# A change to a kernel

A Trainium2 kernel in Tile for eight cores. Each change is traced through the code before it is run; then its result is given, and at the end why.

## The inputs

From the reference program:

~~~python
kernel_name = 'mk_recurrent_d1_jaxref_r4_f56dfe'
_drawn_inputs = setup_float32
def setup_float32(seed: int=0):
    np.random.seed(seed)
    _w = jnp.asarray
    def _L0_attn_setup():
        import jax, jax.numpy as jnp
        import numpy as np
        HEADS = 16
        key = jax.random.key(0)
        ks = jax.random.split(key, 5)
        B, T, D = (2, 512, 512)
        s = 0.02
        return {'x': jax.random.normal(ks[0], (B, T, D), dtype=jnp.float32), 'Wq': jax.random.normal(ks[1], (D, D), dtype=jnp.float32) * s, 'Wk': jax.random.normal(ks[2], (D, D), dtype=jnp.float32) * s, 'Wv': jax.random.normal(ks[3], (D, D), dtype=jnp.float32) * s, 'Wo': jax.random.normal(ks[4], (D, D), dtype=jnp.float32) * s}
    _L0_attn_in = _L0_attn_setup()
    def _L0_ffn_setup():
        import jax, jax.numpy as jnp
        import numpy as np
        LN_EPS = 1e-05
        Q_EPS = 1e-05
        def ternary_quantize(w):
            scale = jnp.mean(jnp.abs(w))
            return jnp.clip(jnp.round(w / (scale + Q_EPS)), -1.0, 1.0)
        def layernorm(x, gamma, beta):
            mu = jnp.mean(x, axis=-1, keepdims=True)
            var = jnp.mean(jnp.square(x - mu), axis=-1, keepdims=True)
            return (x - mu) * jax.lax.rsqrt(var + LN_EPS) * gamma + beta
        key = jax.random.key(0)
        k_x, k_w = jax.random.split(key)
        B, S, D_IN, D_OUT = (4, 512, 512, 512)
        x = jax.random.normal(k_x, (B, S, D_IN), dtype=jnp.float32)
        std = np.sqrt(2.0 / D_OUT).astype(np.float32)
        weight = jax.random.normal(k_w, (D_OUT, D_IN), dtype=jnp.float32) * std
        bias = jnp.zeros((D_OUT,), dtype=jnp.float32)
        ln_gamma = jnp.ones((D_IN,), dtype=jnp.float32)
        ln_beta = jnp.zeros((D_IN,), dtype=jnp.float32)
        return {'x': x, 'weight': weight, 'bias': bias, 'ln_gamma': ln_gamma, 'ln_beta': ln_beta}
    _L0_ffn_in = _L0_ffn_setup()
    _d = {'L0_attn_x': _L0_attn_in['x'], 'L0_attn_Wq': _L0_attn_in['Wq'], 'L0_attn_Wk': _L0_attn_in['Wk'], 'L0_attn_Wv': _L0_attn_in['Wv'], 'L0_attn_Wo': _L0_attn_in['Wo'], 'L0_ffn_weight': _L0_ffn_in['weight'], 'L0_ffn_bias': _L0_ffn_in['bias'], 'L0_ffn_ln_gamma': _L0_ffn_in['ln_gamma'], 'L0_ffn_ln_beta': _L0_ffn_in['ln_beta']}
    _x0 = _d['L0_attn_x']
    _d['L0_attn_x'] = jax.random.normal(jax.random.fold_in(jax.random.key(0), 1), (2, 2048, 512), dtype=_x0.dtype)
    del _x0
    return _d
def setup_float32(seed=0):
    import zlib
    import numpy as np
    out = dict(_drawn_inputs(seed))
    spreads = {'L0_ffn_bias': (0.0, 0.8), 'L0_ffn_ln_gamma': (1.0, 0.6), 'L0_ffn_ln_beta': (0.0, 0.8)}
    factors = {'L0_attn_Wq': 8.0, 'L0_attn_Wk': 8.0}
    for name, (base, spread) in spreads.items():
        noise = np.random.default_rng([zlib.crc32(name.encode()), seed]).standard_normal(out[name].shape)
        drawn = base * np.exp(spread * noise) if base else spread * noise
        out[name] = jnp.asarray(drawn.astype(out[name].dtype))
    for name, factor in factors.items():
        out[name] = (out[name] * factor).astype(out[name].dtype)
    return out
def setup_inputs():
    return {k: jnp.asarray(v).astype(jnp.bfloat16) for k, v in setup_float32(0).items()}
~~~

## The kernel

This version passes the check below.

~~~python
from concourse import bass, mybir
from concourse.replica_groups import get_cc_xor_peer_info
ACT = mybir.ActivationFunctionType
OP = mybir.AluOpType
BF = mybir.dt.bfloat16
F32 = mybir.dt.float32
ENG = mybir.EngineType
N_CORES = 8
GROUPS = [list(range(N_CORES))]
T = 2048
D = 512
P = 128
NT = T // P
DH = 32
VW = 4 * DH
SCALE = 1.0 / (T ** 0.5)
EPS = 1e-5
CHUNKS = [(0, 256), (256, 512), (768, 512), (1280, 512), (1792, 256)]
OWN_TILES = [[0, 4], [1], [2], [3]]
W = 256
NS = T // W
def input_shard_spec():
    eight = ("core_a", "core_b", "hbm")
    return {
        "L0_attn_x": ("core_a", None, None),
        "L0_attn_Wq": (None, eight),
        "L0_attn_Wk": (None, eight),
        "L0_attn_Wv": (None, eight),
    }
def kernel(tc, ins, outs):
    nc = tc.nc
    x, out = ins["L0_attn_x"], outs[0]
    pid = nc.sync.partition_id()
    grp = nc.sync.snap(pid % 4)
    with (
        tc.sbuf_pool(name="const", bufs=1) as cst,
        tc.sbuf_pool(name="data", bufs=1) as dat,
        tc.sbuf_pool(name="work", bufs=2) as wrk,
        tc.sbuf_pool(name="probs", bufs=12) as prb,
        tc.sbuf_pool(name="hold", bufs=7) as hld,
        tc.psum_pool(name="ps_s", bufs=3) as ps_s,
        tc.psum_pool(name="ps_a", bufs=1) as ps_a,
        tc.psum_pool(name="ps_m", bufs=1) as ps_m,
    ):
        def bank(shape, dt, name):
            return ps_m.tile(shape, dt, name=name, tag="bank")
        def evac(on_act, dst, src):
            if on_act:
                nc.scalar.copy(dst, src)
            else:
                nc.vector.tensor_copy(dst, src)
        def own_of(i):
            k = next(k for k, m in enumerate(OWN_TILES) if i in m)
            r0 = sum(CHUNKS[m][1] // 4 for m in OWN_TILES[k] if m < i)
            return k, r0, CHUNKS[i][1] // 4
        xown = [dat.tile([P, D], BF, name=f"xown{k}") for k in range(4)]
        ends = x[:, :, :].rearrange("o (q r) d -> (o q) r d", r=256)[0:8:7, bass.ds(grp * 64, 64), :]
        nc.sync.dma_start(out=xown[0][:], in_=ends)
        for i in (1, 2, 3):
            t0, w = CHUNKS[i]
            src = x[0:1, t0:t0 + w, :][:, bass.ds(grp * P, P), :].rearrange("o p d -> (o p) d")
            nc.sync.dma_start(out=xown[i][:], in_=src)
        wsb = {}
        for name in ("Wk", "Wq", "Wv"):
            w = cst.tile([P, 4, 64], BF, name=f"w_{name}")
            nc.scalar.dma_start(out=w[:], in_=ins[f"L0_attn_{name}"][:, :].rearrange("(k p) c -> p k c", p=P))
            wsb[name] = w
        fw = cst.tile([P, 4, D], BF, name="fw")
        nc.sync.dma_start(out=fw[:], in_=ins["L0_ffn_weight"][:, :].rearrange("(k p) c -> p k c", p=P))
        wo = cst.tile([P, 4, D], BF, name="wo")
        gb = cst.tile([8, P], BF, name="gb")
        brow = cst.tile([1, D], BF, name="brow")
        def late_loads():
            nc.sync.dma_start(out=gb[0:4, :], in_=ins["L0_ffn_ln_gamma"][:].rearrange("(k p) -> k p", p=P))
            nc.sync.dma_start(out=gb[4:8, :], in_=ins["L0_ffn_ln_beta"][:].rearrange("(k p) -> k p", p=P))
            nc.sync.dma_start(out=brow[:], in_=ins["L0_ffn_bias"][:].rearrange("(o d) -> o d", o=1))
            nc.sync.dma_start(out=wo[:], in_=ins["L0_attn_Wo"][:, :].rearrange("(k p) c -> p k c", p=P))
        half = cst.tile([P, 4], F32, name="half")
        nc.gpsimd.memset(half[:], -0.5)
        idn = cst.tile([P, P], BF, name="idn")
        nc.gpsimd.memset(idn[:], 1.0)
        nc.gpsimd.affine_select(out=idn[:], in_=idn[:], pattern=[[-1, P]], base=0, channel_multiplier=1,
                                compare_op=OP.is_equal, fill=0.0)
        ones = cst.tile([1, P], BF, name="ones")
        nc.vector.memset(ones[:], 1.0)
        warm = cst.tile([1, 1], F32, name="warm")
        nc.scalar.activation(warm[:], half[0:1, 0:1], ACT.Exp)
        V = cst.tile([P, NT, VW], BF, name="V")
        fil = cst.tile([P, D], BF, name="fil")
        nc.vector.memset(fil[:], 0.0)
        ones_f = cst.tile([P, P], F32, name="ones_f")
        after = cst.tile([P, NT], BF, name="after")
        one = cst.tile([P, DH], BF, name="one")
        zero = cst.tile([P, D], BF, name="zero")
        vsum = cst.tile([P, NT], F32, name="vsum")
        def late_constants():
            nc.gpsimd.memset(ones_f[:], 1.0)
            nc.gpsimd.memset(one[:], 1.0)
            nc.gpsimd.memset(vsum[:], 0.0)
            nc.gpsimd.iota(after[:], pattern=[[-1, NT]], base=NT - 1, channel_multiplier=0,
                           allow_small_or_imprecise_dtypes=True)
        def spin(n):
            ps = bank([P, D], F32, "spin")
            for _ in range(n):
                nc.tensor.matmul(ps[:], lhsT=fil[:, 0:P], rhs=fil[:], start=True, stop=True)
        stt = [cst.tile([P, 6], F32, name=f"st{k}") for k in range(4)]
        mv = [cst.tile([P, 2], F32, name=f"mv{k}") for k in range(4)]
        rs = [cst.tile([P, 1], F32, name=f"rs{k}") for k in range(4)]
        xn = [dat.tile([P, D], BF, name=f"xn{k}") for k in range(4)]
        xoT = [dat.tile([P, 4, P], BF, name=f"xoT{k}") for k in range(4)]
        def stats(k):
            nc.vector.bn_stats(stt[k][:], xown[k][:])
            nc.vector.bn_aggr(mv[k][:], stt[k][:])
            nc.vector.tensor_scalar_add(rs[k][:], mv[k][:, 1:2], EPS)
            nc.gpsimd.tensor_tensor(rs[k][:], rs[k][:], half[:, 0:1], op=OP.pow)
        def norm(k):
            nc.vector.tensor_scalar(xn[k][:], xown[k][:], mv[k][:, 0:1], rs[k][:, 0:1], OP.subtract, OP.mult)
        def tr_own(k):
            tp = bank([P, 4, P], BF, "tp")
            for d in range(4):
                nc.tensor.transpose(tp[:, d, :], xn[k][:, d * P:(d + 1) * P], idn[:])
            yield 0.3
            evac(True, xoT[k][:], tp[:])
        def send(dst, src, **pattern):
            cc, sems = link
            sem = sems.pop(0)
            inc = cc.remote_dma_broadcast_einops(dst, src, remote_sem=sem, **pattern)
            cc.wait_inc(sem, inc, acquire=[dst])
        def gather(got, rows):
            cc, sems = link
            sem = sems.pop(0)
            for arm in tc.SwitchCoreId([ENG.Pool], n=128):
                rank = arm.logical % N_CORES
                to = [get_cc_xor_peer_info(arm.logical ^ rank ^ r, r, node_id_4=arm.node_id_4) for r in range(N_CORES)]
                if rank:
                    cc.remote_dma(got[rows, rank, :], got[rows, 0, :], remote_sem=sem, pid=to[rank].peer_pid,
                                  routing_id=to[rank].peer_routing_id, dma_engine_mask=to[rank].peer_dma_mask)
                else:
                    total = sum(bin(to[r].peer_dma_mask).count("1") for r in range(1, N_CORES))
                    cc.wait_inc(sem, total, acquire=[got[rows, :, :]])
        xg = [dat.tile([P, N_CORES, 4, w // 4], BF, name=f"xg{i}") for i, (t0, w) in enumerate(CHUNKS)]
        def share(i):
            k, r0, n = own_of(i)
            send(xg[i][:], xoT[k][:, :, r0:r0 + n], repeat="R p k f -> S p R k f")
        qT, kT = {}, {}
        def place(c):
            i = next(i for i, (t0, w) in enumerate(CHUNKS) if t0 <= c * W < t0 + w)
            n = CHUNKS[i][1] // 4
            return i, (c * W - CHUNKS[i][0]) // n, W // n
        def proj_kq(c, name, ps=None, on_act=False):
            i, g0, ng = place(c)
            if ps is None:
                ps = bank([P, W], F32, "proj")[:]
            pz = ps.rearrange("p (g f) -> p g f", g=ng)
            for k in range(4):
                for b in range(2):
                    nc.tensor.matmul(pz[64 * b:64 * b + 64, :, :], lhsT=wsb[name][:, k, :],
                                     rhs=xg[i][:, 4 * b + g0:4 * b + g0 + ng, k, :], start=k == 0, stop=k == 3,
                                     tile_position=(0, 64 * b), skip_group_check=True)
                yield W * 0.00055
            to = kT if name == "Wk" else qT
            to[c] = dat.tile([P, W], BF, name=f"{name}{c}")
            evac(on_act, to[c][:], ps)
        def proj_v(j):
            i, g0, ng = place(j // 2)
            per = ng // 2
            n = P // per
            ps = bank([P, 2, 64], F32, "vps")
            for b in range(2):
                for k in range(4):
                    for u in range(per):
                        g = g0 + (j % 2) * per + u
                        nc.tensor.matmul(ps[u * n:(u + 1) * n, b, :], lhsT=xg[i][:, 4 * b + g, k, :],
                                         rhs=wsb["Wv"][:, k, :], start=k == 0, stop=k == 3,
                                         tile_position=(0, u * n), skip_group_check=True)
                yield 0.16
            nc.vector.tensor_scalar_mul(V[:, j, :], ps[:].rearrange("p b e -> p (b e)"), 0.5)
        mine = [dat.tile([64, 2, w], BF, name=f"mine{i}") for i, (t0, w) in enumerate(CHUNKS)]
        acc, probs, held = {}, {}, {}
        def make_bins(c):
            full = [(j, 0, W) for j in range(2 * c)]
            bins = [[(2 * c, 0, W), (2 * c + 1, P, W - P)]]
            return bins + [full[k:k + 2] for k in range(0, len(full), 2)]
        BINS = [make_bins(c) for c in range(NS)]
        def scores(c, q):
            t0 = c * W
            b = BINS[c][q]
            sc = [ps_s.tile([P, 2, 512], F32, name="sc") for h in range(2)]
            at = 0
            for (j, off, n) in b:
                for g in range(4):
                    r = slice(32 * g, 32 * g + 32)
                    nc.tensor.matmul(sc[g % 2][:, g // 2, at:at + n], lhsT=kT[j // 2][r, j % 2 * P:(j % 2 + 1) * P],
                                     rhs=qT[c][r, off:off + n], start=True, stop=True,
                                     tile_position=(32 * g, 0))
                at += n
            for h in range(2):
                pt = prb.tile([P, 2, 512], BF, name="pt")
                nc.scalar.activation(pt[:, :, 0:at], sc[h][:, :, 0:at], ACT.Exp, scale=SCALE)
                at2 = 0
                for (j, off, n) in b:
                    if j * P >= t0:
                        d = pt[:, :, at2:at2 + P]
                        nc.gpsimd.affine_select(out=d, in_=d, pattern=[[0, 2], [1, P]], base=0,
                                                channel_multiplier=-1, compare_op=OP.is_ge, fill=1.0)
                    at2 += n
                probs[c, q, h] = pt
        def values(c, q):
            b = BINS[c][q]
            last = q == len(BINS[c]) - 1
            if q == 0:
                acc[c] = ps_a.tile([P, 2, W], F32, name="acc")
            ps = acc[c]
            if q == 0:
                for g in range(4):
                    nc.tensor.matmul(ps[32 * g:32 * g + 32, 1, :], lhsT=one[:],
                                     rhs=after[:, 2 * c:2 * c + 2].unsqueeze(2).broadcast_to([P, 2, P]),
                                     start=True, stop=False, tile_position=(0, 32 * g), skip_group_check=True)
            pts = [probs.pop((c, q, h)) for h in range(2)]
            at = 0
            for z, (j, off, n) in enumerate(b):
                for part in range(2):
                    for g in range(4):
                        nc.tensor.matmul(ps[32 * g:32 * g + 32, part, off:off + n],
                                         lhsT=one[:] if part else V[:, j, g * DH:(g + 1) * DH],
                                         rhs=pts[g % 2][:, g // 2, at:at + n], start=False,
                                         stop=last and z == len(b) - 1,
                                         tile_position=(0, 32 * g), skip_group_check=True)
                at += n
            if last:
                if c == NS - 1:
                    for a in range(2):
                        invert(c, acc[c], a)
                        normalise(c, acc[c], a)
                    swap(c)
                else:
                    held[c] = hld.tile([P, 2, W], F32, name="held")
                    nc.vector.tensor_copy(held[c][:], acc.pop(c)[:])
        recvs = [dat.tile([P, N_CORES, w // 4], BF, name=f"recv{i}") for i, (t0, w) in enumerate(CHUNKS)]
        gots = [dat.tile([P, N_CORES, D], BF, name=f"got{k}") for k in range(4)]
        rec = {}
        def invert(c, src, a):
            if a == 0:
                rec[c] = wrk.tile([P, W], F32, name="rec")
            t = slice(a * P, (a + 1) * P)
            nc.vector.reciprocal(rec[c][:, t], src[:, 1, t])
        def normalise(c, src, a):
            i = place(c)[0]
            at = c * W - CHUNKS[i][0] + a * P
            j = 2 * c + a
            for b in range(2):
                r = slice(64 * b, 64 * b + 64)
                nc.vector.scalar_tensor_tensor(mine[i][:, b, at:at + P], src[r, 0, a * P:(a + 1) * P], vsum[r, j:j + 1],
                                         rec[c][r, a * P:(a + 1) * P], op0=OP.add, op1=OP.mult)
        def swap(c):
            i = place(c)[0]
            t0, w = CHUNKS[i]
            if (c + 1) * W == t0 + w:
                send(recvs[i][0:64, :, :], mine[i][:].rearrange("p b (g f) -> p (b g) f", f=w // 4), rearrange="R p S f -> S p R f")
        def release(c):
            h = held.pop(c)
            invert(c, h, 0)
            yield None
            invert(c, h, 1)
            yield None
            i = place(c)[0]
            at = c * W - CHUNKS[i][0]
            o = h[:, 0, :].rearrange("p (a t) -> p a t", t=P)
            nc.gpsimd.tensor_tensor(o, o, vsum[:, 2 * c:2 * c + 2].unsqueeze(2).broadcast_to([P, 2, P]), OP.add)
            for b in range(2):
                r = slice(64 * b, 64 * b + 64)
                nc.gpsimd.tensor_tensor(mine[i][:, b, at:at + W], h[r, 0, :], rec[c][r, :], OP.mult)
            swap(c)
        def tile_sums():
            ps = bank([P, NT], F32, "vs")
            for m in range(NT - 1, 0, -1):
                for g in range(4):
                    nc.tensor.matmul(ps[32 * g:32 * g + 32, 0:m], lhsT=V[:, m, g * DH:(g + 1) * DH], rhs=one[:, 0:m],
                                     start=m == NT - 1, stop=m == 1, tile_position=(0, 32 * g), skip_group_check=True)
            yield 1.0
            nc.vector.tensor_copy(vsum[:, 0:NT - 1], ps[:, 0:NT - 1])
        wqT = cst.tile([P, 4, D], BF, name="wqT")
        wgT = cst.tile([P, 4, D], BF, name="wgT")
        gbT = cst.tile([P, 8], F32, name="gbT")
        betaB = cst.tile([P, 4, P], BF, name="betaB")
        bias2 = cst.tile([P, D], F32, name="bias2")
        wqn = cst.tile([P, 4, D], BF, name="wqn")
        tot = cst.tile([P, 1], F32, name="tot")
        cc2 = cst.tile([P, 4], F32, name="cc2")
        fwf = fw[:].rearrange("p k c -> p (k c)")
        def weight_sum():
            nc.scalar.activation(wqn[:].rearrange("p k c -> p (k c)"), fwf, ACT.Abs, accum_out=tot[:])
        def quantize():
            ps = bank([P, 1], F32, "totp")
            nc.tensor.matmul(ps[:], lhsT=ones_f[:], rhs=tot[:], start=True, stop=True)
            thr = cst.tile([P, 2], F32, name="thr")
            c = 0.5 / (D * D)
            nc.vector.tensor_scalar(thr[:, 0:1], ps[:], c, 0.5 * EPS, OP.mult, OP.add)
            nc.vector.tensor_scalar(thr[:, 1:2], ps[:], -c, -0.5 * EPS, OP.mult, OP.add)
            yield 0.2
            for k in range(4):
                lo = wrk.tile([P, D], BF, name="lo")
                nc.vector.tensor_scalar(lo[:], fw[:, k, :], thr[:, 1:2], None, OP.is_lt)
                nc.vector.scalar_tensor_tensor(wqn[:, k, :], fw[:, k, :], thr[:, 0:1], lo[:], op0=OP.is_gt, op1=OP.subtract)
                yield None
        def gate_terms():
            tg = bank([P, 8], BF, "tg")
            nc.tensor.transpose(tg[:], gb[:], idn[0:8, 0:8])
            yield 0.1
            nc.vector.tensor_copy(gbT[:], tg[:])
            nc.vector.tensor_copy(betaB[:], gbT[:, 4:8].unsqueeze(2).broadcast_to([P, 4, P]))
            den = cst.tile([P, 4], F32, name="den2")
            for k in range(4):
                nc.vector.tensor_scalar(den[:, k:k + 1], mv[k][:, 1:2], 1.0 + EPS, EPS * EPS, OP.mult, OP.add)
            nc.vector.reciprocal(den[:], den[:])
            for k in range(4):
                nc.vector.scalar_tensor_tensor(cc2[:, k:k + 1], mv[k][:, 1:2], EPS, den[:, k:k + 1],
                                               op0=OP.add, op1=OP.mult)
            root = cst.tile([P, 4], F32, name="root")
            nc.gpsimd.memset(root[:], 0.5)
            nc.gpsimd.tensor_tensor(cc2[:], cc2[:], root[:], op=OP.pow)
        def quant_tr(k):
            tp = bank([P, D], BF, "tp")
            for a in range(4):
                nc.tensor.transpose(tp[:, a * P:(a + 1) * P], wqn[:, a, k * P:(k + 1) * P], idn[:])
            yield 0.3
            nc.vector.tensor_copy(wqT[:, k, :], tp[:])
            nc.vector.tensor_scalar(wgT[:, k, :], wqT[:, k, :], gbT[:, k:k + 1], None, OP.mult)
        def gate_bias(z):
            cols = slice(z * 256, (z + 1) * 256)
            ps = bank([P, 256], F32, "bps")
            nc.tensor.matmul(ps[:], lhsT=ones[:], rhs=brow[:, cols], start=True, stop=False)
            for k in range(4):
                nc.tensor.matmul(ps[:], lhsT=betaB[:, k, :], rhs=wqT[:, k, cols], start=False, stop=k == 3)
            yield 0.5
            nc.vector.tensor_copy(bias2[:, cols], ps[:])
        gate = [cst.tile([P, D], F32, name=f"gate{k}") for k in range(4)]
        hs = {}
        def make_gate(a, z):
            cols = slice(z * 256, (z + 1) * 256)
            ps = bank([P, 256], F32, "hps")
            for k in range(4):
                nc.tensor.matmul(ps[:], lhsT=xoT[a][:, k, :], rhs=wgT[:, k, cols], start=k == 0, stop=k == 3)
            yield 0.5
            if z == 0:
                hs[a] = wrk.tile([P, D], F32, name="h")
            nc.vector.scalar_tensor_tensor(hs[a][:, cols], ps[:], cc2[:, a:a + 1], bias2[:, cols], op0=OP.mult, op1=OP.add)
            if z:
                th = wrk.tile([P, D], F32, name="th")
                nc.scalar.activation(th[:], hs[a][:], ACT.Tanh, scale=0.5)
                yield None
                yield None
                nc.vector.scalar_tensor_tensor(gate[a][:], th[:], 1.0, hs[a][:], op0=OP.add, op1=OP.mult)
        def deliver(i, z):
            t0, w = CHUNKS[i]
            own, r0, n = own_of(i)
            rows = slice(r0, r0 + n)
            cols = slice(z * 256, (z + 1) * 256)
            recv, got = recvs[i], gots[own]
            if z == 0:
                nc.vector.tensor_copy(recv[64:P, 0::2, :], recv[0:64, 1::2, :])
            ps = bank([P, 256], F32, "ops")
            for k in range(4):
                nc.tensor.matmul(ps[rows, :], lhsT=recv[:, 2 * k, :], rhs=wo[:, k, cols], start=k == 0, stop=k == 3,
                                 tile_position=(0, r0), skip_group_check=True)
            yield 0.5
            sg = wrk.tile([P, 256], F32, name="sg")
            nc.vector.tensor_tensor(sg[rows, :], ps[rows, :], gate[own][rows, cols], OP.mult)
            nc.vector.tensor_tensor(got[rows, 0, cols], sg[rows, :], xown[own][rows, cols], OP.add)
            if z == 0:
                return
            gather(got, rows)
            for b in range(2):
                dst = out[b, t0:t0 + w, :].rearrange("(g i) d -> i g d", g=4)
                nc.sync.dma_start(out=dst, in_=got[rows, 4 * b:4 * b + 4, :])
        order = [(c, q) for c in range(NS) for q in range(len(BINS[c]))]
        tasks, done, state = [], set(), {"now": 0, "cur": None}
        def task(at, name, f, *a):
            tasks.append((name, at, f, a))
        def start(t):
            tasks.remove(t)
            state["cur"] = (t[0], t[2](*t[3]))
        def piece():
            if state["cur"] is None:
                t = next((t for t in tasks if t[1] <= state["now"]), None)
                if t is None:
                    return
                start(t)
            name, gen = state["cur"]
            for cost in gen:
                if cost is None:
                    return
            done.add(name)
            state["cur"] = None
        def finished(name):
            while name not in done:
                if state["cur"] is None:
                    start(next(t for t in tasks if t[0] == name))
                piece()
        def run(*gens):
            for g in gens:
                for _ in g:
                    pass
        for j in (2, 3):
            task(0, f"v{j}", proj_v, j)
        for n in ("Wk", "Wq"):
            task(1, f"{n}2", proj_kq, 2, n)
        for j in (4, 5):
            task(1, f"v{j}", proj_v, j)
        for c in (3, 4):
            for n in ("Wk", "Wq"):
                task(3, f"{n}{c}", proj_kq, c, n)
        for j in (6, 7, 8, 9):
            task(4, f"v{j}", proj_v, j)
        for c in (5, 6):
            for n in ("Wk", "Wq"):
                task(6, f"{n}{c}", proj_kq, c, n)
        for j in range(10, 16):
            task(7, f"v{j}", proj_v, j)
        task(8, "sums", tile_sums)
        task(8, "gt", gate_terms)
        task(9, "s0", release, 0)
        task(9, "qz", quantize)
        task(10, "s1", release, 1)
        for k in range(4):
            task(10, f"qt{k}", quant_tr, k)
        task(11, "s2", release, 2)
        for z in range(2):
            task(12, f"gb{z}", gate_bias, z)
        for z in range(2):
            task(12, f"g0{z}", make_gate, 0, z)
        for z in range(2):
            task(13, f"d0{z}", deliver, 0, z)
        task(13, "s3", release, 3)
        for z in range(2):
            task(14, f"g1{z}", make_gate, 1, z)
        for z in range(2):
            task(14, f"d1{z}", deliver, 1, z)
        for z in range(2):
            task(17, f"g2{z}", make_gate, 2, z)
        task(17, "s4", release, 4)
        for n in ("Wk", "Wq"):
            task(17, f"{n}7", proj_kq, 7, n)
        for z in range(2):
            task(17, f"g3{z}", make_gate, 3, z)
        for z in range(2):
            task(22, f"d2{z}", deliver, 2, z)
        task(23, "s5", release, 5)
        task(30, "s6", release, 6)
        for z in range(2):
            task(34, f"d3{z}", deliver, 3, z)
        queue = []
        def attend():
            c, q = queue.pop(0)
            for j in {j for j, _, _ in BINS[c][q]} & set(range(2, NT)):
                finished(f"v{j}")
            if (c, q) == order[-1]:
                finished("sums")
            values(c, q)
        link = [None, None]
        shared = [t[:] for t in (*xg, *recvs, *gots)]
        with (
            tc.manual_schedule(engines={ENG.PE, ENG.DVE, ENG.Activation, ENG.Pool}),
            tc.collective(replica_groups=GROUPS, shared_outs=shared, sems=15) as cc,
        ):
            link[:] = cc, list(cc.sems)
            late_constants()
            spin(14)
            stats(0)
            stats(1)
            norm(0)
            run(tr_own(0))
            share(0)
            norm(1)
            run(tr_own(1))
            share(1)
            spin(7)
            weight_sum()
            stats(2)
            stats(3)
            norm(2)
            norm(3)
            u = ps_s.tile([P, 2, 512], F32, name="sc")
            run(proj_kq(0, "Wk", u[:, 0, 0:W], True), proj_kq(0, "Wq", u[:, 1, 0:W]), tr_own(2))
            share(2)
            late_loads()
            for z, (c, q) in enumerate(order):
                state["now"] = z
                if z == 3:
                    nc.vector.memset(zero[:], 0.0)
                    for g in gots:
                        nc.sync.dma_start(out=g[:, 1:N_CORES, :], in_=zero[:].unsqueeze(1).broadcast_to([P, N_CORES - 1, D]))
                if z == 9:
                    for g in gots:
                        nc.vector.memset(g[:, 1, 0:1], 0.0)
                if q == 0 and c > 1:
                    finished(f"Wk{c}")
                    finished(f"Wq{c}")
                scores(c, q)
                queue.append((c, q))
                if z == 0:
                    u = ps_s.tile([P, 2, 512], F32, name="sc")
                    run(proj_kq(1, "Wk", u[:, 0, 0:W]), proj_kq(1, "Wq", u[:, 1, 0:W], True), tr_own(3))
                    share(3)
                    share(4)
                    run(proj_v(0), proj_v(1))
                    continue
                piece()
                if len(queue) > 2:
                    attend()
                piece()
            while queue:
                piece()
                attend()
            for t in list(tasks):
                finished(t[0])
            run(deliver(4, 0), deliver(4, 1))
~~~

## The check

Each version is built for the chip and then run in the instruction-level simulator with its race detector on. The run must end, and the outputs must be finite and agree with the reference within bounds. A version can fail by a data race, a semaphore race, a deadlock, NaN or inf, wrong values, a read of memory that it has not written, or a refusal by the build. The simulator fills memory that was never written with NaN and refuses most reads of bytes that still belong to an earlier tile. Tile gives a tile its slot at its first write; tiles of one tag take their slots in the order in which the code first writes them, while other ready work may be reordered; a deadlock over slots is found when the kernel is built.

## Change 1, to the kernel above

~~~diff
--- before.py
+++ after.py
@@ -120,7 +120,7 @@
             for d in range(4):
                 nc.tensor.transpose(tp[:, d, :], xn[k][:, d * P:(d + 1) * P], idn[:])
             yield 0.3
-            evac(True, xoT[k][:], tp[:])
+            evac(k < 2, xoT[k][:], tp[:])
         def send(dst, src, **pattern):
             cc, sems = link
             sem = sems.pop(0)
@@ -229,6 +229,7 @@
                 at += n
             if last:
                 if c == NS - 1:
+                    finished("sums", *(f"s{e}" for e in range(NS - 1)))
                     for a in range(2):
                         invert(c, acc[c], a)
                         normalise(c, acc[c], a)
@@ -258,11 +259,11 @@
             if (c + 1) * W == t0 + w:
                 send(recvs[i][0:64, :, :], mine[i][:].rearrange("p b (g f) -> p (b g) f", f=w // 4), rearrange="R p S f -> S p R f")
         def release(c):
+            finished("sums")
             h = held.pop(c)
-            invert(c, h, 0)
-            yield None
-            invert(c, h, 1)
-            yield None
+            for a in range(2):
+                invert(c, h, a)
+                yield
             i = place(c)[0]
             at = c * W - CHUNKS[i][0]
             o = h[:, 0, :].rearrange("p (a t) -> p a t", t=P)
@@ -290,24 +291,27 @@
         fwf = fw[:].rearrange("p k c -> p (k c)")
         def weight_sum():
             nc.scalar.activation(wqn[:].rearrange("p k c -> p (k c)"), fwf, ACT.Abs, accum_out=tot[:])
-        def quantize():
+        thr = cst.tile([P, 2], F32, name="thr")
+        def threshold():
             ps = bank([P, 1], F32, "totp")
             nc.tensor.matmul(ps[:], lhsT=ones_f[:], rhs=tot[:], start=True, stop=True)
-            thr = cst.tile([P, 2], F32, name="thr")
             c = 0.5 / (D * D)
             nc.vector.tensor_scalar(thr[:, 0:1], ps[:], c, 0.5 * EPS, OP.mult, OP.add)
             nc.vector.tensor_scalar(thr[:, 1:2], ps[:], -c, -0.5 * EPS, OP.mult, OP.add)
-            yield 0.2
-            for k in range(4):
-                lo = wrk.tile([P, D], BF, name="lo")
-                nc.vector.tensor_scalar(lo[:], fw[:, k, :], thr[:, 1:2], None, OP.is_lt)
-                nc.vector.scalar_tensor_tensor(wqn[:, k, :], fw[:, k, :], thr[:, 0:1], lo[:], op0=OP.is_gt, op1=OP.subtract)
-                yield None
+            yield
+        def quantize(k):
+            finished("thr")
+            lo = wrk.tile([P, D], BF, name="lo")
+            nc.vector.tensor_scalar(lo[:], fw[:, k, :], thr[:, 1:2], None, OP.is_lt)
+            nc.vector.scalar_tensor_tensor(wqn[:, k, :], fw[:, k, :], thr[:, 0:1], lo[:], op0=OP.is_gt, op1=OP.subtract)
+            yield
         def gate_terms():
             tg = bank([P, 8], BF, "tg")
             nc.tensor.transpose(tg[:], gb[:], idn[0:8, 0:8])
-            yield 0.1
+            yield
             nc.vector.tensor_copy(gbT[:], tg[:])
+        def gate_scales():
+            finished("gt")
             nc.vector.tensor_copy(betaB[:], gbT[:, 4:8].unsqueeze(2).broadcast_to([P, 4, P]))
             den = cst.tile([P, 4], F32, name="den2")
             for k in range(4):
@@ -319,7 +323,9 @@
             root = cst.tile([P, 4], F32, name="root")
             nc.gpsimd.memset(root[:], 0.5)
             nc.gpsimd.tensor_tensor(cc2[:], cc2[:], root[:], op=OP.pow)
+            yield
         def quant_tr(k):
+            finished(f"qz{k}", "gt")
             tp = bank([P, D], BF, "tp")
             for a in range(4):
                 nc.tensor.transpose(tp[:, a * P:(a + 1) * P], wqn[:, a, k * P:(k + 1) * P], idn[:])
@@ -327,6 +333,7 @@
             nc.vector.tensor_copy(wqT[:, k, :], tp[:])
             nc.vector.tensor_scalar(wgT[:, k, :], wqT[:, k, :], gbT[:, k:k + 1], None, OP.mult)
         def gate_bias(z):
+            finished("gs", *(f"qt{k}" for k in range(4)))
             cols = slice(z * 256, (z + 1) * 256)
             ps = bank([P, 256], F32, "bps")
             nc.tensor.matmul(ps[:], lhsT=ones[:], rhs=brow[:, cols], start=True, stop=False)
@@ -337,6 +344,7 @@
         gate = [cst.tile([P, D], F32, name=f"gate{k}") for k in range(4)]
         hs = {}
         def make_gate(a, z):
+            finished(f"gb{z}")
             cols = slice(z * 256, (z + 1) * 256)
             ps = bank([P, 256], F32, "hps")
             for k in range(4):
@@ -348,15 +356,17 @@
             if z:
                 th = wrk.tile([P, D], F32, name="th")
                 nc.scalar.activation(th[:], hs[a][:], ACT.Tanh, scale=0.5)
-                yield None
-                yield None
-                nc.vector.scalar_tensor_tensor(gate[a][:], th[:], 1.0, hs[a][:], op0=OP.add, op1=OP.mult)
+                def last():
+                    nc.vector.scalar_tensor_tensor(gate[a][:], th[:], 1.0, hs[a][:], op0=OP.add, op1=OP.mult)
+                    yield
+                side(state["now"] + 2, f"gate{a}", last)
         def deliver(i, z):
             t0, w = CHUNKS[i]
             own, r0, n = own_of(i)
             rows = slice(r0, r0 + n)
             cols = slice(z * 256, (z + 1) * 256)
             recv, got = recvs[i], gots[own]
+            finished(f"g{own}1", f"gate{own}", *(f"s{c}" for c in range((t0 + w) // W) if c < NS - 1))
             if z == 0:
                 nc.vector.tensor_copy(recv[64:P, 0::2, :], recv[0:64, 1::2, :])
             ps = bank([P, 256], F32, "ops")
@@ -374,34 +384,59 @@
                 dst = out[b, t0:t0 + w, :].rearrange("(g i) d -> i g d", g=4)
                 nc.sync.dma_start(out=dst, in_=got[rows, 4 * b:4 * b + 4, :])
         order = [(c, q) for c in range(NS) for q in range(len(BINS[c]))]
-        tasks, done, state = [], set(), {"now": 0, "cur": None}
+        tasks, sides, done, state = [], [], set(), {"now": 0, "cur": None}
         def task(at, name, f, *a):
             tasks.append((name, at, f, a))
-        def start(t):
-            tasks.remove(t)
-            state["cur"] = (t[0], t[2](*t[3]))
+        def side(at, name, f, *a):
+            sides.append((name, at, f, a))
         def piece():
+            t = next((t for t in tasks if t[1] <= state["now"]), None)
+            if t:
+                tasks.remove(t)
+                for _ in t[2](*t[3]):
+                    pass
+                done.add(t[0])
+        def side_piece():
             if state["cur"] is None:
-                t = next((t for t in tasks if t[1] <= state["now"]), None)
+                t = next((t for t in sides if t[1] <= state["now"]), None)
                 if t is None:
                     return
-                start(t)
+                sides.remove(t)
+                state["cur"] = t[0], t[2](*t[3])
             name, gen = state["cur"]
-            for cost in gen:
-                if cost is None:
-                    return
-            done.add(name)
-            state["cur"] = None
-        def finished(name):
-            while name not in done:
-                if state["cur"] is None:
-                    start(next(t for t in tasks if t[0] == name))
-                piece()
+            try:
+                next(gen)
+            except StopIteration:
+                done.add(name)
+                state["cur"] = None
+        def finished(*names):
+            for n in names:
+                if n in done:
+                    continue
+                t = next((t for t in tasks if t[0] == n), None)
+                if t:
+                    tasks.remove(t)
+                    for _ in t[2](*t[3]):
+                        pass
+                    done.add(n)
+                    continue
+                if state["cur"]:
+                    for _ in state["cur"][1]:
+                        pass
+                    done.add(state["cur"][0])
+                    state["cur"] = None
+                    if n in done:
+                        continue
+                t = next(t for t in sides if t[0] == n)
+                sides.remove(t)
+                for _ in t[2](*t[3]):
+                    pass
+                done.add(n)
         def run(*gens):
             for g in gens:
                 for _ in g:
                     pass
-        for j in (2, 3):
+        for j in range(4):
             task(0, f"v{j}", proj_v, j)
         for n in ("Wk", "Wq"):
             task(1, f"{n}2", proj_kq, 2, n)
@@ -412,6 +447,9 @@
                 task(3, f"{n}{c}", proj_kq, c, n)
         for j in (6, 7, 8, 9):
             task(4, f"v{j}", proj_v, j)
+        task(5, "thr", threshold)
+        for k in range(4):
+            side(6, f"qz{k}", quantize, k)
         for c in (5, 6):
             for n in ("Wk", "Wq"):
                 task(6, f"{n}{c}", proj_kq, c, n)
@@ -419,43 +457,25 @@
             task(7, f"v{j}", proj_v, j)
         task(8, "sums", tile_sums)
         task(8, "gt", gate_terms)
-        task(9, "s0", release, 0)
-        task(9, "qz", quantize)
-        task(10, "s1", release, 1)
+        side(11, "gs", gate_scales)
+        for c, z in enumerate((9, 9, 9, 12, 17, 23, 30)):
+            side(z, f"s{c}", release, c)
         for k in range(4):
-            task(10, f"qt{k}", quant_tr, k)
-        task(11, "s2", release, 2)
+            task(11, f"qt{k}", quant_tr, k)
         for z in range(2):
             task(12, f"gb{z}", gate_bias, z)
-        for z in range(2):
-            task(12, f"g0{z}", make_gate, 0, z)
-        for z in range(2):
-            task(13, f"d0{z}", deliver, 0, z)
-        task(13, "s3", release, 3)
-        for z in range(2):
-            task(14, f"g1{z}", make_gate, 1, z)
-        for z in range(2):
-            task(14, f"d1{z}", deliver, 1, z)
-        for z in range(2):
-            task(17, f"g2{z}", make_gate, 2, z)
-        task(17, "s4", release, 4)
         for n in ("Wk", "Wq"):
-            task(17, f"{n}7", proj_kq, 7, n)
-        for z in range(2):
-            task(17, f"g3{z}", make_gate, 3, z)
-        for z in range(2):
-            task(22, f"d2{z}", deliver, 2, z)
-        task(23, "s5", release, 5)
-        task(30, "s6", release, 6)
-        for z in range(2):
-            task(34, f"d3{z}", deliver, 3, z)
+            task(13, f"{n}7", proj_kq, 7, n)
+        for i in range(4):
+            for z in range(2):
+                task((13, 14, 17, 19)[i], f"g{i}{z}", make_gate, i, z)
+            for z in range(2):
+                task((16, 18, 23, 34)[i], f"d{i}{z}", deliver, i, z)
         queue = []
         def attend():
             c, q = queue.pop(0)
-            for j in {j for j, _, _ in BINS[c][q]} & set(range(2, NT)):
+            for j in {j for j, _, _ in BINS[c][q]}:
                 finished(f"v{j}")
-            if (c, q) == order[-1]:
-                finished("sums")
             values(c, q)
         link = [None, None]
         shared = [t[:] for t in (*xg, *recvs, *gots)]
@@ -475,13 +495,12 @@
             run(tr_own(1))
             share(1)
             spin(7)
-            weight_sum()
             stats(2)
             stats(3)
             norm(2)
             norm(3)
-            u = ps_s.tile([P, 2, 512], F32, name="sc")
-            run(proj_kq(0, "Wk", u[:, 0, 0:W], True), proj_kq(0, "Wq", u[:, 1, 0:W]), tr_own(2))
+            run(proj_kq(0, "Wk", ps_s.tile([P, 2, 512], F32, name="sc")[:, 0, 0:W], True),
+                proj_kq(0, "Wq", ps_a.tile([P, 2, W], F32, name="acc")[:, 0, :]), tr_own(2))
             share(2)
             late_loads()
             for z, (c, q) in enumerate(order):
@@ -499,19 +518,20 @@
                 scores(c, q)
                 queue.append((c, q))
                 if z == 0:
-                    u = ps_s.tile([P, 2, 512], F32, name="sc")
-                    run(proj_kq(1, "Wk", u[:, 0, 0:W]), proj_kq(1, "Wq", u[:, 1, 0:W], True), tr_own(3))
+                    weight_sum()
+                    run(proj_kq(1, "Wk", ps_s.tile([P, 2, 512], F32, name="sc")[:, 0, 0:W]),
+                        proj_kq(1, "Wq", ps_a.tile([P, 2, W], F32, name="acc")[:, 0, :]), tr_own(3))
                     share(3)
                     share(4)
-                    run(proj_v(0), proj_v(1))
                     continue
                 piece()
+                side_piece()
                 if len(queue) > 2:
                     attend()
                 piece()
             while queue:
                 piece()
+                side_piece()
                 attend()
-            for t in list(tasks):
-                finished(t[0])
+            finished(*(t[0] for t in tasks + sides))
             run(deliver(4, 0), deliver(4, 1))
~~~

### Trace

**1. The diff in order.**
- `tr_own`: the `xoT` copy goes to ACT for k 0 and 1, and to DVE for k 2 and 3.
- `values`: a `finished(...)` call is added before the final normalise.
- `release`: it gains `finished("sums")`, and its two inverts become a loop.
- `quantize`: it splits into `threshold` and `quantize(k)`; `thr` is hoisted.
- `gate_terms`: its tail moves to `gate_scales`.
- `quant_tr`, `gate_bias`, `make_gate` and `deliver` gain `finished` calls; the last gate operation becomes the side job `gate{a}`.
- Scheduler: `piece` runs a whole task, and `side_piece` steps a side job by one yield. The task times change.
- `weight_sum` moves behind `scores(0, 0)`.
- The Wq projections for c = 0 and 1 move from the `sc` tile to an `acc` tile in `ps_a`; Wk1 and Wq1 are now both evacuated on DVE.
- `proj_v(0)` and `proj_v(1)` become tasks.

**2. PSUM banks and slots.** Does `ps_a.tile([P, 2, W], F32, name="acc")` add a bank? It has the name and shape of `acc[c]`, at 2 x 256 x 4 = 2048 bytes. The pools stay at 3 x 2 + 1 + 1 = 8 banks, and the single `acc` slot passes Wq0 -> Wq1 -> `acc[0]`. Wq0 is read by a DVE copy emitted before Wq1's matmuls, and Wq1's copy comes before `values(0, 0)` at z=2. Each wait points backward in program order, so no slot cycle forms. The `sc` first writes are Wk0, two from scores(0,0), then Wk1, which reuses Wk0's slot after its ACT copy. That is backward too.

**3. Written bits in the acc bank.** Do Wq1's leftovers add into `acc[0]`? In `values`, q == 0 starts with four matmuls, g = 0..3, on part 1 with `start=True`. The Trainium skill's PSUM page says such a matmul clears the bits of the whole 2 KiB bank in the quadrants it writes. Part 0 then finds clear bits and overwrites. The projection uses `start=k == 0` separately for b=0 (quadrants 0-1) and b=1 (quadrants 2-3), so neither clears the other's sums.

**4. Task trips by hand.** BINS give c+1 entries per c, 36 in all; c starts at z = 0,1,3,6,10,15,21,28. Item z-2 is attended at z.
- z1: v0, v1. z2: v2, attend (0,0) with v0 and v1 done, v3.
- z3: `finished` runs Wk2 and Wq2, then v4, v5. z4: Wk3, Wq3. z5: Wk4, Wq4.
- z6: v6, v7. z7: v8, v9. z8: Wk5, Wq5. z9: Wk6, Wq6. z10 to z12: v10 to v15.
- z13: sums, gt. z14 and z15: qt0 to qt3. z16: gb0, gb1. z17: Wk7, Wq7.
- z18: g00, g01. z19: d00, d01. z20: g10, g11. z21: d10, d11. z22: g20, g21. z23: d20, d21. z24: g30, g31. z34: d30, d31.

Scores for c=7 come at z=28, well after Wk7. Any missing V tile would be forced by `finished(f"v{j}")`. `tile_sums` itself forces nothing, yet it runs at z13 after v15, so it reads a complete V.

**5. Side trips.** At z6 qz0 begins and pulls "thr" out of the tasks; z7 ends it. The remaining qz jobs fill z8 to z13. gs takes z14 and z15, with gt done at z13. s0 takes z16 to z18, and s1 begins at z19. At z21 d10 asks for `gate1`: the current side s1 is drained and marked, `gate1` runs from `sides`, then s2. Side s3 runs z21-z22 and is drained by d20 at z23, which then runs gate2 and s4. s5 takes z23 to z25, gate3 z26-z27, s6 z30 to z32.

**6. Generator re-entry or a missing name.** Can `finished` iterate a generator that is already executing? That needs a side job that asks for another side. `quantize` asks for "thr", `gate_scales` for "gt", `release` for "sums": all are tasks, found by the first branch, and none of those three calls `finished`. `last` asks for nothing. Tasks that ask for sides run from `piece`, when the current side is suspended. `gate{a}` is registered during g{a}1, and `deliver` names `f"g{own}1"` first, so the lookup succeeds. For d00, `gate0` is in `sides` from z18.

**7. `held` before `release`.** `held[c]` is set at z = 2, 4, 7, 11, 16, 22, 29 for c = 0..6. The releases start at z16, z19, z21, z21, z23, z23, z30. The tightest is s5, at z23 against z22; s6 has z30 against z29. `hld` has 7 slots for 7 tiles.

**8. Rotating work tiles.** `h` and `th` have two slots each, and the final gate read is deferred. A third `h` first written before gate a's last read is emitted would be a slot cycle. gate0 is emitted at z19 before g10 at z20; gate1 at z21 before g20; gate2 at z23 before g30. At most one is pending. `rec` is allocated in an invert and its readers are emitted before two more allocations, as only one side is ever open.

**9. Weight path.** `weight_sum` writes `wqn` and `tot` on ACT at z0; `threshold` reads `tot` at z6, and `quantize` overwrites `wqn` afterwards. Both follow in program order, so Tile orders them. `gbT` is written at z13, before `quant_tr` reads it at z14; `betaB` is written in gs at z14 before gb0 at z16; `cc2` is written there before g00. `quant_tr` for all k precedes gate_bias. All names are written first.

**10. Cross-core order.** Could a peer's gather land in `got` while the zero DMA of z=3 is in flight? The DVE memsets at z=9 wait for those DMAs. s0's inverts follow on DVE at z16 and z17; Pool reads `rec[0]`, writes `mine[0]`, and only then sends. A peer delivers after receiving from every core. So a first remote write to `got` lies behind every core's memset. Nothing calls `finished("s0")` before d00 at z19.

**11. Semaphores and sends.** There are 5 shares, 5 swaps and 5 gathers, equal to `sems=15`. The pop order is one static program order on all cores. Chunk 1 is sent in s2 after s1's half, chunk 2 in s4 after s3, chunk 3 in s6 after s5. d10 reads `recvs[1]` right after its send is issued; that is a stall, with `acquire=[dst]` ordering it. Every core issues its send before it meets such a wait, so no cross-core circle appears.

**12. Ending.** The last `values` call forces sums and s0 to s6, all already done. No current side remains, and `tasks + sides` is empty, so nothing is dropped. `deliver(4, ...)` needs g01 and gate0, both done, and chunk 4's swap, emitted in the last `values` call.

**13. Operand legality.** DVE reads of the `tp` and acc banks into bf16 SBUF are allowed. Pool touches only SBUF, such as `h`, `rec`, `vsum`, `mine`.

**14. Weighing.** No fault was found. The riskiest new access is the Wq projection in the `acc` slot, closed by `start=True` on the part 1 matmuls and by the DVE copy emitted before the slot's next owner. The second is the deferred gate operation, closed by `finished(f"g{own}1", f"gate{own}", ...)`. The forecast is that the version passes.

Verdict before the run: it passes the check (chance of passing: 88 in 100).

### Result

The version passed the check.

## Why change 1 passed

A near version read memory that it had not written, or went out of bounds:

~~~text
concourse.bass_interp.WorkerFailure: Worker process crashed during simulation: 1 (exit code 1), 2 (exit code 1), 3 (exit code 1), 4 (exit code 1), 5 (exit code 1), 6 (exit code 1), 8 (exit code 1)
Worker 1 raised RuntimeError: Attempt to read data for sbuf tensor thr_203 (id: 75) accessed memory that's uninitialized
(The other workers' errors are in this exception's `raised`, and on stderr.)
~~~

From that version to this one:

~~~diff
--- before.py
+++ after.py
@@ -260,4 +260,5 @@
                 send(recvs[i][0:64, :, :], mine[i][:].rearrange("p b (g f) -> p (b g) f", f=w // 4), rearrange="R p S f -> S p R f")
         def release(c):
+            finished("sums")
             h = held.pop(c)
             for a in range(2):
@@ -300,4 +301,5 @@
             yield
         def quantize(k):
+            finished("thr")
             lo = wrk.tile([P, D], BF, name="lo")
             nc.vector.tensor_scalar(lo[:], fw[:, k, :], thr[:, 1:2], None, OP.is_lt)
@@ -310,4 +312,5 @@
             nc.vector.tensor_copy(gbT[:], tg[:])
         def gate_scales():
+            finished("gt")
             nc.vector.tensor_copy(betaB[:], gbT[:, 4:8].unsqueeze(2).broadcast_to([P, 4, P]))
             den = cst.tile([P, 4], F32, name="den2")
@@ -323,4 +326,5 @@
             yield
         def quant_tr(k):
+            finished(f"qz{k}", "gt")
             tp = bank([P, D], BF, "tp")
             for a in range(4):
@@ -330,4 +334,5 @@
             nc.vector.tensor_scalar(wgT[:, k, :], wqT[:, k, :], gbT[:, k:k + 1], None, OP.mult)
         def gate_bias(z):
+            finished("gs", *(f"qt{k}" for k in range(4)))
             cols = slice(z * 256, (z + 1) * 256)
             ps = bank([P, 256], F32, "bps")
@@ -340,4 +345,5 @@
         hs = {}
         def make_gate(a, z):
+            finished(f"gb{z}")
             cols = slice(z * 256, (z + 1) * 256)
             ps = bank([P, 256], F32, "hps")
~~~

The weak place is the order in which code is emitted. The side job `qz0` may start at z=6, and its first instruction reads `thr[:, 1:2]`. `threshold` is released at z=5, but `piece` takes the first eligible task in list order, and v6 to v9 (released at 4) stand ahead of it. By recount, z=6 emits v6, then the side job, then v7; z=7 emits v8 and v9. Left to its place in the list, `thr` would be emitted first at z=8.

`finished("thr")` at the head of `quantize` takes the task out of `tasks` and runs its matmul and both DVE writes before `lo` is computed. Tile then sees write before read and orders them.

The near version lacks that line, so `qz0` reads `thr` two trips before its writer. Its message names that tile: `sbuf tensor thr_203 ... accessed memory that's uninitialized`. The message gives no instruction, but only `quantize` reads `thr`, and by the list order only qz0 is emitted before `threshold`, with its `is_lt` as the first read. The other five added calls find their names already done in this schedule, so `finished("thr")` is the only one that changes the order.

The deciding rule comes from the code (list order of `piece`) and the message (an unwritten read is refused). In the kernel before the change, one generator `quantize` wrote `thr` before its own loop read it.

The trace in hindsight. The forecast was right. Step 5 decided it: "At z6 qz0 begins and pulls "thr" out of the tasks". It does not say that v6 to v9 would otherwise come first, so that without the call the read precedes the write; step 9 only notes the resulting order. The final step ranks the `acc` slot and the deferred gate operation as riskiest and leaves `thr` out, though the near version broke there. The recounted schedule, 36 trips, 8 banks, `held` times and 15 semaphores agree. The pass settles, for the simulator only, the doubts over the `acc` slot, the side jobs and the cross-core order; a chip run is not run.

To carry over. When a generator is split into separately scheduled jobs, compute from the queue's list order, not the release times alone, when the writer of each shared tile is emitted, and check that it comes before the first reader, if need be forced by a call such as `finished("thr")`.
